# Per-subject linear map, top-two expert routing, and shared and expert feed-forward layers

A Trainium2 kernel in raw Bass, and a series of changes to it. Each change is traced through the code, then its result is given.

The kernel handles 4096 tokens as 32 tiles of 128 rows: a per-subject map gives each tile's rows, PE transposes them and computes gate logits, and top-two routing follows. The front work on tiles 4 to 31 is interleaved with the first four blocks of a shared FFN's first part; the experts run next and the shared FFN's second part last. Feed-forward matrix products split both operands into high and low F32R halves and sum three passes in PSUM. The SP queue loads and stores, GpSimd selects maps and gathers rows, ScalarE writes high halves and activations, and VectorE writes low halves and evacuates banks. Each engine runs its own instruction stream, and explicit semaphores order everything between the engines.

## The inputs

The reference program's inputs, by name, type and shape:

~~~text
x: float32 [64, 64, 512]
itok_B_0_7: int32 [64]
L0_cond_weights: float32 [8, 64, 64]
L0_ffn_gate_w: float32 [8, 512]
L0_ffn_expert_fc1: float32 [8, 352, 512]
L0_ffn_expert_fc2: float32 [8, 352, 512]
L0_ffn_expert_proj: float32 [8, 512, 352]
L0_ffn_shared_fc1: float32 [1408, 512]
L0_ffn_shared_fc2: float32 [1408, 512]
L0_ffn_shared_proj: float32 [512, 1408]
L0_ffn_shared_gate_w: float32 [1, 512]
~~~

## The kernel

This version passes the check below. Parts that the changes do not touch are left out, as marked.

~~~python
from contextlib import ExitStack
import concourse.bass as bass
from concourse import mybir
ALU = mybir.AluOpType
ACT = mybir.ActivationFunctionType
AX_X = mybir.AxisListType.X
F32 = mybir.dt.float32
F32R = mybir.dt.float32r
BF16 = mybir.dt.bfloat16
I32 = mybir.dt.int32
U32 = mybir.dt.uint32
P = 128
BATCH, CIN, C = 64, 64, 512
DOUT = 64
NSUB = 8
TOKENS = BATCH * DOUT
TILES = TOKENS // P
LEAD = 4
SLOTS = 8
FULL = (TILES - LEAD) // SLOTS
LAST = (TILES - LEAD) % SLOTS
KC = C // P
E = 8
F = 352
FCH = [(0, 128), (128, 128), (256, 96)]
FS = 1408
SCH = FS // P
PARTS = [list(range(0, 5)), list(range(5, 11))]
REGION = [[0, 1, 2, 3, 4], [3, 4, 5, 0, 1, 2]]
RAW12 = [[0, 1, 2, 3, 4], [3, 4, 0, 1, 2, 3]]
RAWP = [[0, 1, 2, 3, 4], [3, 4, 0, 1, 2, 5]]
EARLY = [2, 3]
BT = 4
BLOCKS = TILES // BT
BN = BT * P
TS = 256
HALVES = 2 * TOKENS // P + E - 1
WHOLE = 2 * TOKENS // TS
SINGLE = HALVES - 2 * WHOLE
XT = WHOLE + SINGLE
GROUPS = SINGLE - 1
TAIL = 2 + 4 * GROUPS + 2
KEYS = []
# ... lines 44 to 51 left out
CHOICES = 2 * TILES
GRP = 8
THR = TOKENS // TS
BIG = -3.0e38
CONST = {}
# ... lines 57 to 61 left out
NCONST = _at
def build_program(nc, x, subj, cond_w, gates, ew12, ewp, sw12, swp, consts, out):
    xf_dram = nc.dram_tensor("xf_rows", (TOKENS, C), F32, kind="Internal").ap()
    xt_dram = nc.dram_tensor("xf_transposed", (TILES, P, C), F32, kind="Internal").ap()
    part_dram = nc.dram_tensor("partial_rows", (TOKENS, C), F32, kind="Internal").ap()
    slot_dram = nc.dram_tensor("slot_rows", (HALVES * P, C), F32, kind="Internal").ap()
# ... lines 68 to 70 left out
    with ctx:
        def sb(name, shape, dt):
            return ctx.enter_context(nc.sbuf_tensor(name, shape, dt))
        def sem(name):
            return ctx.enter_context(nc.semaphore(name))
# ... lines 76 to 96 left out
        w12_lo = sb("w12_lo", [P, 6144], F32R)
        wp_hi = sb("wp_hi", [P, 3072], F32R)
        wp_lo = sb("wp_lo", [P, 3072], F32R)
        h_hi = sb("h_hi", [P, 6, BN], F32R)
        h_lo = sb("h_lo", [P, 6, BN], F32R)
        raw12 = sb("raw12", [P, 5632], F32)
        rawp = sb("rawp", [P, 3072], F32)
        g_sb = sb("g_sb", [P, 1024], F32)
        h_sb = sb("h_sb", [P, 1024], F32)
        picked = sb("picked", [P, 2, 2, C], F32)
        x_tiles = picked[:, :, :, :].rearrange("p a b c -> p (a b) c")
        xt = sb("xt", [P, 2, KC, P], F32)
        xt_in = sb("xt_in", [P, BT, C], F32)
# ... lines 110 to 140 left out
        def const(name, parts=P):
            a, n = CONST[name]
            return cst[0:parts, a:a + n]
        ident = const("ident")
        bank_t = [ctx.enter_context(nc.psum_tensor(f"bank_t{i}", [P, 512], F32)) for i in range(2)]
        bank_o = [ctx.enter_context(nc.psum_tensor(f"bank_o{i}", [P, 512], F32)) for i in range(2)]
        bank_h = [ctx.enter_context(nc.psum_tensor(f"bank_h{i}", [P, 512], F32)) for i in range(4)]
        lead_bank = bank_t + bank_o
        consts_in = sem("consts_in")
        ident_in = sem("ident_in")
        gate_w_in = sem("gate_w_in")
        fx_loaded = [sem(f"fx_loaded{i}") for i in range(4)]
        maps_in = sem("maps_in")
        map_zeroed = sem("map_zeroed")
        lead_hi = sem("lead_hi")
        first_w_hi = sem("first_w_hi")
        map_ready = sem("map_ready")
        cond_done = sem("cond_done")
        frow_ready = sem("frow_ready")
        frow_stored = [sem(f"frow_stored{i}") for i in range(4)]
        ft_done = sem("ft_done")
        fxt_stored = [sem(f"fxt_stored{i}") for i in range(2)]
        fxt_ready = sem("fxt_ready")
        routed = sem("routed")
# ... lines 165 to 170 left out
        ranks_done = sem("ranks_done")
        ranks_kept = sem("ranks_kept")
        ids_ready = sem("ids_ready")
        ids_used = sem("ids_used")
        routing_done = sem("routing_done")
        def x_count(n, b):
            return b + (1, KC)[n]
        def xt_chunk(k):
            return xt_in[:, :, k * P:(k + 1) * P]
        def chunk(x, k):
            return x[:, k, :].rearrange("p (r t) -> p r t", r=BT)
        class Ffn:
            def __init__(self, n):
# ... lines 184 to 206 left out
        def at_least(eng, s, value):
            if not isinstance(value, int) or value > 0:
                eng.wait_ge(s, value)
        def all_xf_stored(eng):
            for u in range(4):
                eng.wait_ge(frow_stored[u], 16 * (TILES // 4))
        def all_y_stored(eng):
            for u in range(2):
                eng.wait_ge(y_stored[u], 16 * ((XT + 1 - u) // 2))
# ... lines 216 to 228 left out
        PIECES = KC + len(FCH)
        block = ctx.enter_context(nc.Block())
        @block.sync
        def _(sp):
            def front_load(t, u):
                sp.dma_start(x_tiles[:, u, :], x_rows[bass.ds(t * P, P), :]).then_inc(fx_loaded[u], 16)
            def front_store(t, u):
                sp.wait_ge(frow_ready, t + 1)
                sp.dma_start(xf_dram[bass.ds(t * P, P), :], rows[:, u, :]).then_inc(frow_stored[u], 16)
            def front_store_xt(t, u):
                sp.wait_ge(fxt_ready, t + 1)
                sp.dma_start(xt_dram[bass.ds(t, 1), :, :].rearrange("t p n -> (t p) n"),
                             xt[:, u, :, :].rearrange("p k t -> p (k t)")).then_inc(fxt_stored[u], 16)
            def lead_store(t):
                front_store(t, t)
                sp.wait_ge(fxt_ready, t + 1)
                sp.dma_start(xt_dram[t], xt_in[:, t, :]).then_inc(fxt_stored[t % 2], 16)
            def front_slot(t, k, load, follows=True):
                if follows:
                    front_store_xt(t - 1, (k - 1) % 2)
                if load:
                    sp.wait_ge(cond_done, t + 1)
                    front_load(t + 4, k % 4)
                front_store(t, k % 4)
            sp.dma_start(subj_sb[:, :], subj).then_inc(maps_in, 16)
            for k in range(2):
                sp.dma_start(maps[64 * k:64 * k + 64, :, :], cond_w.rearrange("s c d -> c s d")).then_inc(maps_in, 16)
            front_load(0, 0)
            sp.dma_start(cst[:, 0:P], consts[:, 0:P]).then_inc(ident_in, 16)
            for t in range(1, 4):
                front_load(t, t)
            def load_raw(n, q):
                f, ch = shared[n], PARTS[n][q]
                up, down = RAW12[n][q], RAWP[n][q]
                sp.dma_start(raw12[:, up * 1024:(up + 1) * 1024], sw12[ch]).then_inc(f.raw_loaded[q], 16)
                sp.dma_start(rawp[:, down * 512:(down + 1) * 512], swp[ch]).then_inc(f.raw_loaded[q], 16)
            def load_xt(n, b):
                sp.dma_start(xt_in[:, :, :], xt_dram[bass.ds(b * BT, BT), :, :].rearrange("r p n -> p r n")
                             ).then_inc(shared[n].rows_loaded[0], 16)
            def load_res(n, b):
                sp.dma_start(res[:, :, :], (x_rows, part_dram)[n][bass.ds(b * BN, BN), :].rearrange("(r p) c -> p r c", p=P)
                             ).then_inc(res_loaded[n], 16)
            def store_res(n, b):
                sp.wait_ge(shared[n].o_kept, BT * (b + 1))
                sp.dma_start((part_dram, out_rows)[n][bass.ds(b * BN, BN), :].rearrange("(r p) c -> p r c", p=P),
                             res[:, :, :]).then_inc(res_stored[n], 16)
            def shared_step(n, b):
                sp.wait_ge(shared[n].x_lo, x_count(n, b))
                load_xt(n, b + 1)
                store_res(n, b)
                sp.wait_ge(res_stored[n], 16 * (b + 1))
                load_res(n, b + 1)
            def front_step(b, slots):
                first = isinstance(b, int) and b == 0
                for k in range(slots):
                    front_slot(LEAD + SLOTS * b + k, k, slots == SLOTS, not first or k > 0)
                    if k == (4 if first else 1):
                        sp.wait_ge(shared[0].x_lo, b + 1)
                        if first:
                            sp.wait_ge(routed, LEAD)
                        for u in range(2):
                            sp.wait_ge(fxt_stored[u], 16 * (2 * b + 4))
                        load_xt(0, b + 1)
                if slots < SLOTS:
# ... lines 293 to 296 left out
            load_raw(0, 0)
            sp.dma_start(gate_w[:, :, :], gates).then_inc(gate_w_in, 16)
            for t in range(4):
                sp.wait_ge(cond_done, t + 1)
                front_load(t + 4, t)
                if t == 0:
# ... lines 303 to 318 left out
            def load_expert(i, u):
                e = sp.value_load(tile_expert[0:1, bass.ds(i, 1)], min_val=0, max_val=E - 1)
                sp.dma_start(raw12[:, u * 2816:(u + 1) * 2816], ew12[bass.ds(e, 1), :, :].rearrange("e p n -> (e p) n")
                             ).then_inc(ex.raw_loaded[u], 16)
                w = ewp[bass.ds(e, 1), :, :].rearrange("e f c -> (e f) c")
                sp.dma_start(rawp[:, u * 1536:u * 1536 + 1024].rearrange("p (k c) -> p k c", k=2),
                             w[0:256, :].rearrange("(k p) c -> p k c", p=P)).then_inc(ex.raw_loaded[u], 16)
                sp.dma_start(rawp[0:96, u * 1536 + 1024:(u + 1) * 1536], w[256:F, :]).then_inc(ex.raw_loaded[u], 16)
            sp.wait_ge(routing_done, 1)
            sp.wait_ge(shared[0].w_lo, 2 * len(PARTS[0]))
            load_expert(0, 0)
            load_expert(1, 1)
            sp.wait_ge(shared[0].x_lo, BLOCKS)
            load_xt(1, 0)
            store_res(0, BLOCKS - 1)
            def store_whole(i, q, u):
                sp.wait_ge(ex.o_kept, 2 * (i + 1))
                sp.dma_start(slot_dram[bass.ds(q * TS, TS), :].rearrange("(r p) c -> p r c", p=P),
                             res[:, 2 * u:2 * u + 2, :]).then_inc(y_stored[u], 16)
            def next_load(i, u):
                sp.wait_ge(ex.w_lo, PIECES * (i + 1))
                load_expert(i + 2, u)
            def whole_step(i, q, u):
                next_load(i, u)
                store_whole(i, q, u)
            def single_and_whole(i, g, q):
                next_load(i, 0)
                next_load(i + 1, 1)
                sp.wait_ge(ex.o_kept, 2 * (i + 1))
                sp.dma_start(slot_dram[bass.ds((2 * WHOLE + g) * P, P), :], res[:, 0, :]).then_inc(y_stored[0], 16)
                store_whole(i + 1, q, 1)
            for u in range(2):
# ... lines 351 to 359 left out
            whole_step(XT - 3, XT - 3 - SINGLE, 0)
            sp.wait_ge(ex.w_lo, PIECES * (XT - 1))
            for q in range(2):
                load_raw(1, q)
            sp.wait_ge(ex.w_lo, PIECES * XT)
            for q in range(2, 5):
                load_raw(1, q)
            store_whole(XT - 2, XT - 2 - SINGLE, 1)
            sp.wait_ge(shared[1].w_lo, 1)
            load_raw(1, 5)
            store_whole(XT - 1, XT - 1 - SINGLE, 0)
            sp.wait_ge(res_stored[0], 16 * BLOCKS)
            all_y_stored(sp)
            load_res(1, 0)
            with sp.Fori(0, BLOCKS - 1) as b:
                shared_step(1, b)
            for r in range(BT):
                t = TILES - BT + r
                sp.wait_ge(shared[1].o_kept, t + 1)
                sp.dma_start(out_rows[t * P:(t + 1) * P, :], res[:, r, :]).then_inc(res_stored[1], 16)
            sp.wait_ge(res_stored[1], 16 * (BLOCKS - 1 + BT))
        @block.gpsimd
        def _(pool):
            nc.gpsimd.memset(wblk[:, :, :], 0.0).then_inc(map_zeroed, 1)
            pool.wait_ge(map_zeroed, 1)
            pool.wait_ge(maps_in, 48)
            def front_maps(t, u):
                at_least(pool, cond_done, t - 3)
                for k in range(2):
                    s = pool.value_load(subj_sb[0:1, bass.ds(2 * t + k, 1)], min_val=0, max_val=NSUB - 1)
                    c = slice(64 * k, 64 * k + 64)
                    nc.gpsimd.tensor_copy(wblk[c, u, c], maps[c, bass.ds(s, 1), :].rearrange("p s d -> p (s d)")
                                          ).then_inc(map_ready, 1)
            for t in range(4):
                front_maps(t, t)
            with pool.Fori(1, TILES // 4) as it:
                for u in range(4):
                    front_maps(4 * it + u, u)
            pool.wait_ge(routing_done, 1)
            all_xf_stored(pool)
            def gather_rows(i, u, block, blocks=2):
                at_least(pool, ex.t_done, 2 * i - 2)
                nc.gpsimd.tensor_copy(idx_stage[:, 2 * u:2 * u + blocks], token_of[:, bass.ds(block, blocks)])
                pool.drain()
                for r in range(blocks):
                    s = 2 * u + r
                    pool.indirect_dma_start(rows[:, s, :], None, xf_dram,
                                            bass.IndirectOffsetOnAxis(idx_stage[:, s:s + 1].bitcast(U32), 0),
                                            ).then_inc(ex.rows_loaded[u], 16)
            for u in range(2):
                gather_rows(u, u, 2 * u)
            with pool.Fori(0, GROUPS) as g:
                gather_rows(2 + 4 * g, 0, 2 * WHOLE + g, 1)
                for c in range(1, 4):
                    gather_rows(2 + 4 * g + c, c % 2, 2 * (1 + 3 * g + c))
            gather_rows(TAIL - 2, 0, HALVES - 1, 1)
            gather_rows(TAIL - 1, 1, 2 * (TAIL - 1 - SINGLE))
            with pool.Fori(0, (XT - 1 - TAIL) // 2) as it:
                for u in range(2):
                    gather_rows(TAIL + 2 * it + u, u, 2 * (TAIL - SINGLE + u) + 4 * it)
            gather_rows(XT - 1, 0, 2 * (WHOLE - 1))
            all_y_stored(pool)
            def gather_slots(t, u):
                at_least(pool, picked_used, t - 1)
                nc.gpsimd.tensor_copy(idx_stage[:, 2 * u:2 * u + 2], slot_of[:, :, bass.ds(t, 1)].rearrange("p a b -> p (a b)"))
                pool.drain()
                for k in range(2):
                    pool.indirect_dma_start(picked[:, u, k, :], None, slot_dram,
                                            bass.IndirectOffsetOnAxis(idx_stage[:, 2 * u + k:2 * u + k + 1].bitcast(U32), 0),
                                            ).then_inc(picked_in[u], 16)
            pool.wait_ge(ex.rows_loaded[0], 32 * ((XT + 1) // 2) - 16 * SINGLE)
            gather_slots(0, 0)
            gather_slots(1, 1)
            with pool.Fori(1, TILES // 2) as it:
                for u in range(2):
                    gather_slots(2 * it + u, u)
        @block.tensor
        def _(pe):
            def front_map(t, k, bank, loads):
                pe.wait_ge(fx_loaded[k % 4], 16 * loads)
                pe.wait_ge(map_ready, 2 * (t + 1))
                pe.matmul(bank[:, :], wblk[:, k % 4, :], x_tiles[:, k % 4, :], start=True, stop=True).then_inc(cond_done, 1)
            def front_transpose(t, k, c, bank):
                if c == 0:
                    pe.wait_ge(frow_ready, t + 1)
                    if not (isinstance(t, int) and t < LEAD):
                        pe.wait_ge(fxt_ready, t)
                m = pe.transpose(bank[:, c * P:(c + 1) * P], rows[:, k % 4, c * P:(c + 1) * P], ident)
                if c == KC - 1:
                    m.then_inc(ft_done, 1)
            def front_route(t, k, c, bank, source=None):
                if c == 0:
                    pe.wait_ge(fxt_ready, t + 1)
                    if not (isinstance(t, int) and t < 2):
                        pe.wait_ge(logits_kept, t)
                m = pe.matmul(bank[:, 0:E + 1], xt[:, k % 2, c, :] if source is None else source, gate_w[:, c, :], start=(c == 0), stop=(c == KC - 1))
                if c == KC - 1:
                    m.then_inc(routed, 1)
            for t in range(LEAD):
                front_map(t, t, bank_h[t], 1)
            pe.wait_ge(ident_in, 16)
            for t in range(LEAD):
                for c in range(KC):
                    front_transpose(t, t, c, lead_bank[t])
            pe.wait_ge(gate_w_in, 16)
            pe.wait_ge(frow_ready, LEAD)
            for t in range(2):
                for c in range(KC):
                    front_route(t, t, c, bank_h[2 + t], xt_in[:, t, c * P:(c + 1) * P])
            def front_piece(b, k, c, bank, slots):
                t = LEAD + SLOTS * b + k
                lead = isinstance(b, int) and b == 0
                if k <= slots and not (lead and k == 0):
                    front_transpose(t - 1, k - 1, c, bank_t[1])
                if k <= slots + 1:
                    front_route(t - 2, k - 2, c, bank, xt_in[:, t - 2, c * P:(c + 1) * P] if lead and k < 2 else None)
            def front_slot_map(b, k):
                t = LEAD + SLOTS * b + k
                pe.wait_ge(frow_ready, t)
                front_map(t, k, bank_t[0], 2 * b + (LEAD + k) // 4 + 1)
            def transpose_rows(f, n, r, source, ks=range(KC), counts=1):
                if 0 in ks:
                    at_least(pe, f.x_lo, n + r - 1)
                for k in ks:
                    m = pe.transpose(bank_t[r % 2][:, k * P:(k + 1) * P], source[:, k * P:(k + 1) * P], ident)
                if KC - 1 in ks:
                    m.then_inc(f.t_done, counts)
            def product(dst, stat, moving, first, last, small=None):
                (sh, sl), (mh, ml) = stat, moving
                for i, (a, m) in enumerate(((sh, mh), (sh, ml), (sl, mh))):
                    mm = pe.matmul(dst, a, m, start=(first and i == 0), stop=(last and i == 2))
                    if small:
                        small(i)
                return mm
            def shared_stage1(n, b, between=None, front=0):
                f, chunks = shared[n], len(PARTS[n])
                in_pieces = n == 1 and isinstance(b, int) and b == 0
                if not in_pieces:
                    pe.wait_ge(f.x_lo, x_count(n, b))
                for j in range(chunks):
                    if isinstance(b, int) and b == 0:
                        pe.wait_ge(f.w_lo, 2 * j + 1)
                    if front:
                        if j == 1:
                            pe.wait_ge(logits_kept, LEAD + SLOTS * b - 2)
                    last = max(q for q in range(-2, j) if q % chunks % 2 == j % 2)
                    at_least(pe, f.h_mul, b * chunks + last + 1)
                    for h in range(2):
                        if front and (j, h) == (0, 1):
                            at_least(pe, f.o_kept, BT * b)
                        for k in range(KC):
                            if in_pieces and (j, h) == (0, 0):
                                pe.wait_ge(f.x_lo, k + 1)
                            a = REGION[n][j] * 1024 + k * 256 + h * P
                            m = product(bank_h[2 * (j % 2) + h][:, :], (w12_hi[:, a:a + P], w12_lo[:, a:a + P]),
                                        (x_hi[:, k, :], x_lo[:, k, :]), k == 0, k == KC - 1)
                            if h == 1 and k == KC - 1:
                                m.then_inc(f.h_full, 1)
                            if h == 1 and front:
                                front_piece(b, j, k, bank_o[1], front)
                    if j < front:
                        front_slot_map(b, j)
                    if between:
                        between(j)
            def shared_row(n, b, r, front=0):
                f, chunks = shared[n], len(PARTS[n])
                at_least(pe, f.o_kept, b * BT + r - 1)
                if front and r == 1:
                    pe.wait_ge(logits_kept, LEAD + SLOTS * b + 3)
                for j in range(chunks):
                    if r == 0:
                        pe.wait_ge(f.h_lo, b * chunks + j + 1)
                        if isinstance(b, int) and b == 0:
                            pe.wait_ge(f.w_lo, 2 * j + 2)
                    c = slice(r * P, (r + 1) * P)
                    w = slice(REGION[n][j] * 512, (REGION[n][j] + 1) * 512)
# ... lines 536 to 539 left out
                    if front and r < 3 and j >= 1:
                        if r == 0 and j == 1:
                            pe.wait_ge(f.h_mul, b * chunks + chunks - 1)
                        front_piece(b, chunks + r, j - 1, bank_h[3], front)
                if r < 3 and chunks + r < front:
                    front_slot_map(b, chunks + r)
            def shared_step(n, b, between=None, after_row=None, front=0):
                shared_stage1(n, b, between, front)
                for r in range(BT):
                    shared_row(n, b, r, front)
                    if after_row:
                        after_row(r)
            def rank_products():
                both = both_bf[:, :, :].rearrange("p e t -> p (e t)")
                pe.wait_ge(both_ready, 1)
                pe.matmul(bank_t[0][:, 0:E * TILES], before_bf[:, :], both, start=True, stop=True)
                pe.matmul(bank_t[1][:, 0:E * TILES], ones_bf[:, :], both, start=True, stop=True).then_inc(ranks_done, 1)
# ... lines 557 to 565 left out
            def at(steps):
                return lambda j: [step() for step in steps.get(j, [])]
            def table(g):
                return [lambda: slot_table(g)]
# ... lines 570 to 584 left out
            def up_product(i, u, j, h, k, start, stop):
                f0, fn = FCH[j]
                a = u * 2816 + k * 2 * F + h * F + f0
                return product(bank_h[j][0:fn, h * TS:(h + 1) * TS], (w12_hi[:, a:a + fn], w12_lo[:, a:a + fn]),
                               (x_hi[:, k, 0:TS], x_lo[:, k, 0:TS]), start, stop)
# ... lines 590 to 595 left out
            def expert_stage1(i, u):
                pe.wait_ge(ex.x_lo, 2 * (i + 1))
                pe.wait_ge(ex.w_lo, PIECES * i + KC)
                for j in range(3):
                    whole_chunk(i, u, j)
# ... lines 601 to 612 left out
                            def small(pas, at=3 * (2 * r + k)):
                                q = at + pas
                                if ks != (2,) and q < row_tiles * KC:
                                    transpose_rows(ex, 2 * (i + 1), q // KC, rows[:, 2 * (1 - u) + q // KC, :], (q % KC,),
                                                   3 - row_tiles)
# ... lines 618 to 621 left out
            def whole_step(i, u, loaded, row_tiles=2):
                expert_stage1(i, u)
                pe.wait_ge(ex.rows_loaded[1 - u], loaded)
                expert_stage2(i, u, row_tiles)
# ... lines 626 to 631 left out
                        def small(pas, at=3 * k):
                            q = at + pas
                            if h == 0 and q < 2 * KC:
                                transpose_rows(ex, 2 * (i + 1), q // KC, rows[:, 2 + q // KC, :], (q % KC,))
# ... lines 636 to 638 left out
            def single_transpose(i, g):
                pe.wait_ge(ex.h_mul, 3 * (i + 1))
                for j, (f0, fn) in enumerate(FCH):
                    m = pe.transpose(bank_h[3][0:fn, j * P:(j + 1) * P], h_sb[:, f0:f0 + fn], ident)
                m.then_inc(single_turned, 1)
# ... lines 644 to 652 left out
            def single_and_whole(i, g, loaded, loaded_next):
# ... lines 654 to 656 left out
                for k in range(KC):
                    pe.wait_ge(ex.w_lo, PIECES * (i + 1) + k + 1)
                    for j in range(2):
                        for h in range(2):
                            m = up_product(i + 1, 1, j, h, k, k == 0 and h == 0, k == KC - 1 and h == 1)
                        if k == KC - 1:
                            m.then_inc(ex.h_full, 1)
                    if k == 0:
                        single_transpose(i, g)
# ... lines 666 to 692 left out
        def _(act):
            copy = lambda o, i: nc.scalar.activation(o, i, ACT.Copy)
            def front_rows(t, k, bank, stores):
                act.wait_ge(cond_done, t + 1)
                if not (isinstance(stores, int) and stores == 0):
                    act.wait_ge(frow_stored[k % 4], 16 * stores)
                    act.wait_ge(ft_done, t - 3)
                copy(rows[:, k % 4, :], bank[:, :]).then_inc(frow_ready, 1)
            def front_slot(b, k):
                front_rows(LEAD + SLOTS * b + k, k, bank_t[0], 2 * b + (LEAD + k) // 4)
            def split_xt(n, b):
                f = shared[n]
                act.wait_ge(f.rows_loaded[0], 16 * (b + n))
                copy(x_hi[:, :, :].rearrange("p k (r t) -> p r k t", r=BT),
                     xt_in[:, :, :].rearrange("p r (k t) -> p r k t", k=KC)).then_inc(f.x_hi, 1)
            def split_x(f, n, r):
                act.wait_ge(f.t_done, n + r + 1)
                copy(x_hi[:, :, r * P:(r + 1) * P], bank_t[r % 2][:, :].rearrange("p (k t) -> p k t", k=KC)
                     ).then_inc(f.x_hi, 1)
            def split_shared(n, q, part=(0, 1)):
                act.wait_ge(shared[n].raw_loaded[q], 32)
                pieces = list(shared_pieces(n, q))
                for k in part:
                    raw, hi, _ = pieces[k]
                    copy(hi, raw).then_inc(shared[n].w_hi, 1)
            def gates(n, b, ahead=0, front=0):
                f, chunks = shared[n], len(PARTS[n])
                for j in range(chunks):
                    if ahead and j + ahead < chunks:
                        split_shared(n, j + ahead)
                    act.wait_ge(f.h_full, b * chunks + j + 1)
                    nc.scalar.activation(g_sb[:, (j % 2) * BN:(j % 2 + 1) * BN], bank_h[2 * (j % 2)][:, :], ACT.Silu
                                         ).then_inc(f.g_ready, 1)
                    if j < front:
                        front_slot(b, j)
            def block_gate(b):
                rest = isinstance(b, int) and b == FULL + 1
                act.wait_ge(logits_kept, TILES if rest else BT * (b + 1))
                ts = slice(b * BT, TILES) if rest else bass.ds(b * BT, BT)
                nc.scalar.activation(s_gate[:, ts], logits[:, E, ts], ACT.Sigmoid).then_inc(gate_ready, 1)
            def shared_step(n, b, ahead=0, front=0, gate=True):
                gates(n, b, ahead, front)
                if n == 0 and gate:
                    block_gate(b)
                late = SLOTS - 1 if front == SLOTS else len(PARTS[0])
                for k in range(len(PARTS[0]), late):
                    front_slot(b, k)
                split_xt(n, b + 1)
                for k in range(late, front):
                    front_slot(b, k)
            def routing_exps():
                act.wait_ge(shifted, 1)
                nc.scalar.activation(tmp[:, :, :], tmp[:, :, :], ACT.Exp).then_inc(exps, 1)
                nc.scalar.activation(small[:, 2, :], small[:, 2, :], ACT.Exp).then_inc(exps, 1)
            for t in range(LEAD):
                front_rows(t, t, bank_h[t], 0)
            for t in range(LEAD):
                act.wait_ge(fxt_ready, t + 1)
                copy(x_hi[:, :, t * P:(t + 1) * P], xt_in[:, t, :].rearrange("p (k t) -> p k t", k=KC)
                     ).then_inc(lead_hi, 1)
            split_shared(0, 0, (1,))
            split_shared(0, 1)
            shared_step(0, 0, EARLY[0], SLOTS)
            with act.Fori(1, FULL) as b:
                shared_step(0, b, front=SLOTS)
            shared_step(0, FULL, front=LAST)
            shared_step(0, FULL + 1)
            routing_exps()
            with act.Fori(FULL + 2, BLOCKS - 1) as b:
                shared_step(0, b, gate=False)
            gates(0, BLOCKS - 1)
            def split_w(i, u, part):
                pieces = list(expert_pieces(u))
                for k in part:
                    raw, hi, _ = pieces[k]
                    copy(hi, raw).then_inc(ex.w_hi, 1)
            def w_waits(i, u, loads):
                act.wait_ge(ex.raw_loaded[u], 48 * loads)
                at_least(act, ex.o_full, 2 * (i - 1))
            def keep_y(i, u, stores):
                for r in range(2):
                    act.wait_ge(ex.o_full, 2 * i + r + 1)
                    if not (isinstance(stores, int) and stores == 0):
                        act.wait_ge(y_stored[u], 16 * stores)
                    elif r == 0:
                        act.wait_ge(res_stored[0], 16 * BLOCKS)
                    copy(res[:, 2 * u + r, :], bank_o[r][:, :]).then_inc(ex.o_kept, 1)
            def expert_gate(i, j):
                fn = FCH[j][1]
                act.wait_ge(ex.h_full, 3 * i + j + 1)
                nc.scalar.activation(g_sb[0:fn, j * TS:(j + 1) * TS], bank_h[j][0:fn, 0:TS], ACT.Silu).then_inc(ex.g_ready, 1)
            def whole_step(i, u, it, gate_first=False, row_tiles=2):
                for j in range(3):
                    if gate_first:
                        expert_gate(i, j)
                    if j == 0:
                        w_waits(i + 1, 1 - u, it + 1 + u)
                    split_w(i + 1, 1 - u, (2 * j, 2 * j + 1))
                    if not gate_first:
                        expert_gate(i, j)
                if row_tiles == 1:
                    act.wait_ge(ex.t_done, 2 * (i + 2))
                    copy(x_hi[:, :, TS:TS + P], bank_t[0][:, :].rearrange("p (k t) -> p k t", k=KC)).then_inc(ex.x_hi, 2)
                else:
                    for r in range(2):
# ... lines 798 to 840 left out
            with act.Fori(TAIL // 2, (XT - 1) // 2) as it:
                for u in range(2):
                    whole_step(2 * it + u, u, it)
            act.wait_ge(ex.o_full, 2 * (XT - 1))
            for j in range(3):
                if j < 2:
                    split_shared(1, j)
                expert_gate(XT - 1, j)
            act.wait_ge(shared[1].rows_loaded[0], 16)
            for k in range(KC):
                copy(chunk(x_hi, k), xt_chunk(k)).then_inc(shared[1].x_hi, 1)
            split_shared(1, 2)
            keep_y(XT - 1, 0, (XT - 1) // 2)
# ... lines 854 to 858 left out
        def _(dve):
            steps = [0]
            def link(ins):
                steps[0] += 1
                ins.then_inc(dve_step, 1)
                dve.wait_ge(dve_step, steps[0])
            def front_xt(t, k, bank, stores):
                dve.wait_ge(ft_done, t + 1)
                at_least(dve, routed, t - 1)
                if not (isinstance(stores, int) and stores == 0):
                    dve.wait_ge(fxt_stored[k % 2], 16 * stores)
                nc.vector.tensor_copy(xt[:, k % 2, :, :], bank[:, :].rearrange("p (k t) -> p k t", k=KC)
                                      ).then_inc(fxt_ready, 1)
            def front_logits(t, bank):
                dve.wait_ge(routed, t + 1)
                nc.vector.tensor_copy(logits[:, :, bass.ds(t, 1)].rearrange("p e t -> p (e t)"), bank[:, 0:E + 1]
                                      ).then_inc(logits_kept, 1)
            def front_slot(b, k, slots):
                t = LEAD + SLOTS * b + k
                if k <= slots and not (isinstance(b, int) and b == 0 and k == 0):
                    front_xt(t - 1, k - 1, bank_t[1], 4 * b + (LEAD + k - 1) // 2)
                if k <= slots + 1:
                    front_logits(t - 2, bank_o[1] if k < len(PARTS[0]) else bank_h[3])
            lg = logits[:, 0:E, :]
            rev = const("rev").rearrange("p (e t) -> p e t", e=E)
            (prev, cnt, tiles, pairs, over, upto, first, odd, odd_upto, odd_first, limit, base, jump, shift, zero) = (
                percnt[:, k, :] for k in range(15))
            def over_e(a):
                return a.rearrange("p e t -> p t e")
            def spread(a):
                return a.unsqueeze(1).to_broadcast([P, E, TILES])
            def by_expert(a):
                return a.unsqueeze(2).to_broadcast([P, E, TILES])
            def flat(a):
                return a.rearrange("p e t -> p (e t)")
# ... lines 894 to 899 left out
            def route_first():
                top(lg, small[:, 0, :], top1)
                link(nc.vector.scalar_tensor_tensor(out=rest[:, :, :], in0=top1[:, :, :], scalar=BIG, in1=lg,
                                                    op0=ALU.mult, op1=ALU.add))
            def route_second():
                top(rest[:, :, :], small[:, 1, :], top2)
                nc.vector.tensor_tensor(both_bf[:, :, :], top1[:, :, :], top2[:, :, :], ALU.add).then_inc(both_ready, 1)
                nc.vector.tensor_tensor(small[:, 2, :], small[:, 1, :], small[:, 0, :], ALU.subtract)
                nc.vector.tensor_tensor(tmp[:, :, :], lg, spread(small[:, 0, :]), ALU.subtract).then_inc(shifted, 1)
            def route_weights():
                dve.wait_ge(exps, 2)
# ... lines 911 to 915 left out
            def expert_starts():
                dve.wait_ge(ranks_done, 1)
                nc.vector.tensor_copy(flat(rest), bank_t[0][:, 0:E * TILES])
                nc.vector.tensor_copy(flat(total), bank_t[1][:, 0:E * TILES]).then_inc(ranks_kept, 1)
                dve.wait_ge(ranks_kept, 1)
                link(nc.vector.tensor_tensor_scan(out=flat(scan), data0=flat(total), data1=flat(tmp), initial=0.0,
# ... lines 922 to 990 left out
            def hidden(f, n, j, fn, width, bank2, tok):
# ... lines 992 to 994 left out
                dve.wait_ge(f.h_mul, n + 1)
                nc.vector.tensor_copy(h_hi[0:fn, j, 0:width], h_sb[0:fn, g]).then_inc(f.h_hi, 1)
                dve.wait_ge(f.h_hi, n + 1)
                nc.vector.tensor_tensor(h_lo[0:fn, j, 0:width], h_sb[0:fn, g], h_hi[0:fn, j, 0:width], ALU.subtract
                                        ).then_inc(f.h_lo, 1)
            def rest_x(f, n, r):
                dve.wait_ge(f.x_hi, n + 1)
                c = slice(r * P, (r + 1) * P)
                nc.vector.tensor_tensor(x_lo[:, :, c], bank_t[r % 2][:, :].rearrange("p (k t) -> p k t", k=KC),
                                        x_hi[:, :, c], ALU.subtract).then_inc(f.x_lo, 1)
            def split_shared(n, q, part=(0, 1)):
                pieces = list(shared_pieces(n, q))
                for k in part:
                    raw, hi, lo = pieces[k]
                    dve.wait_ge(shared[n].w_hi, 2 * q + k + n)
                    nc.vector.tensor_tensor(lo, raw, hi, ALU.subtract).then_inc(shared[n].w_lo, 1)
            def rest_xt(n, b):
                dve.wait_ge(shared[n].x_hi, x_count(n, b) - (n == 0))
                nc.vector.tensor_tensor(x_lo[:, :, :].rearrange("p k (r t) -> p r k t", r=BT),
                                        xt_in[:, :, :].rearrange("p r (k t) -> p r k t", k=KC),
                                        x_hi[:, :, :].rearrange("p k (r t) -> p r k t", r=BT), ALU.subtract
                                        ).then_inc(shared[n].x_lo, 1)
            def hiddens(n, b, ahead=0, between=None, front=0):
                f, chunks = shared[n], len(PARTS[n])
                for j in range(chunks):
                    if ahead and j + ahead < chunks:
                        split_shared(n, j + ahead)
                    if front:
                        front_slot(b, j, front)
                    hidden(f, b * chunks + j, j, P, BN, bank_h[2 * (j % 2) + 1][:, :], j % 2)
                    if between:
                        between(j)
# ... lines 1027 to 1038 left out
            def shared_tail(n, b, front=0):
                if n == 0 and not (isinstance(b, int) and b > FULL + 1):
                    dve.wait_ge(gate_ready, b + 1)
                dve.wait_ge(res_loaded[n], 16 * (b + 1))
                for r in range(BT):
                    if front and r < 3:
                        front_slot(b, len(PARTS[0]) + r, front)
                    row_sum(n, b, r)
                    if r == (2 if front == SLOTS else 0):
                        rest_xt(n, b + 1)
            def steps_of(at):
                return lambda j: at[j]() if j in at else None
            dve.wait_ge(shared[0].raw_loaded[0], 32)
            raw, hi, lo = next(shared_pieces(0, 0))
            nc.vector.tensor_copy(hi, raw).then_inc(first_w_hi, 1)
            dve.wait_ge(first_w_hi, 1)
            nc.vector.tensor_tensor(lo, raw, hi, ALU.subtract).then_inc(shared[0].w_lo, 1)
            for t in range(LEAD):
                dve.wait_ge(ft_done, t + 1)
                nc.vector.tensor_copy(xt_in[:, t, :], lead_bank[t][:, :]).then_inc(fxt_ready, 1)
            for t in range(LEAD):
                dve.wait_ge(lead_hi, t + 1)
                c = slice(t * P, (t + 1) * P)
                lo = nc.vector.tensor_tensor(x_lo[:, :, c], xt_in[:, t, :].rearrange("p (k t) -> p k t", k=KC),
                                             x_hi[:, :, c], ALU.subtract)
            lo.then_inc(shared[0].x_lo, 1)
            for t in range(2):
                front_logits(t, bank_h[2 + t])
            split_shared(0, 0, (1,))
            split_shared(0, 1)
            hiddens(0, 0, EARLY[0], front=SLOTS)
            shared_tail(0, 0, front=SLOTS)
            with dve.Fori(1, FULL) as b:
                hiddens(0, b, front=SLOTS)
                shared_tail(0, b, front=SLOTS)
            hiddens(0, FULL, front=LAST)
# ... lines 1075 to 1093 left out
            def split_w(i, u, part):
                pieces = list(expert_pieces(u))
                for k in part:
                    raw, hi, lo = pieces[k]
                    dve.wait_ge(ex.w_hi, PIECES * i + k + 1)
                    nc.vector.tensor_tensor(lo, raw, hi, ALU.subtract).then_inc(ex.w_lo, 1)
            def expert_hidden(i, j):
                fn = FCH[j][1]
                hidden(ex, 3 * i + j, j, fn, TS, bank_h[j][0:fn, TS:2 * TS], j)
            def whole_step(i, u, hidden_first=False, row_tiles=2):
# ... lines 1104 to 1109 left out
                if row_tiles == 1:
                    dve.wait_ge(ex.x_hi, 2 * (i + 2))
                    nc.vector.tensor_tensor(x_lo[:, :, TS:TS + P], bank_t[0][:, :].rearrange("p (k t) -> p k t", k=KC),
                                            x_hi[:, :, TS:TS + P], ALU.subtract).then_inc(ex.x_lo, 2)
# ... lines 1114 to 1177 left out
def constants():
    import numpy as np
    c = {
        "ident": np.eye(P),
        "before": np.triu(np.ones((P, P)), 1),
        "rev": np.tile(np.repeat(E - np.arange(E), TILES), (P, 1)),
        "col": np.tile(np.arange(P), (P, 1)),
        "pidx": np.arange(P)[:, None],
        "choice_tile": np.tile(np.arange(CHOICES) % TILES, (P, 1)),
        "thr": np.tile(np.arange(THR) * TS, (P, 1)),
        "key": np.tile(np.array(KEYS), (P, 1)),
        "single_key": np.tile(HALVES - 1 - np.array(KEYS), (P, 1)),
    }
    return np.ascontiguousarray(np.concatenate([c[k] for k in CONST], axis=1).astype(np.float32))
def kernel(x, itok_B_0_7, L0_cond_weights, L0_ffn_gate_w, L0_ffn_expert_fc1, L0_ffn_expert_fc2, L0_ffn_expert_proj,
# ... lines 1193 to 1213 left out
    for name, a in arrays.items():
        a = np.ascontiguousarray(a)
        sent[name] = a
        aps.append(nc.dram_tensor(name, a.shape, mb.dt.from_np(a.dtype), kind="ExternalInput").ap())
    out = nc.dram_tensor("out", (BATCH, DOUT, C), mb.dt.float32, kind="ExternalOutput").ap()
# ... lines 1219 to 1222 left out
~~~

## The check

Each version is built for the chip and then run in the instruction-level simulator with its race detector on. The run must end, and the outputs must be finite and agree with the reference within bounds. A version can fail by a data race (a PSUM bank conflict among them), a semaphore race, a deadlock, NaN or inf, wrong values, a read of memory that it has not written, or a refusal by the build. The simulator fills memory that was never written with NaN and refuses most reads of bytes that still belong to an earlier tile.

## Change 1, to the kernel above

~~~diff
--- before.py
+++ after.py
@@ -100,6 +100,10 @@
         h_hi = sb("h_hi", [P, 6, BN], F32R)
         h_lo = sb("h_lo", [P, 6, BN], F32R)
         raw12 = sb("raw12", [P, 5632], F32)
+        fx_hi_at = [w12_hi[:, 5120 + u * C:5120 + (u + 1) * C] for u in range(2)]
+        fx_lo_at = [w12_lo[:, 5120 + u * C:5120 + (u + 1) * C] for u in range(2)]
+        maps_hi, maps_lo = (h[:, 5, :].rearrange("p (s d) -> p s d", s=NSUB) for h in (h_hi, h_lo))
+        blk_hi, blk_lo = (w[:, 2560:3072].rearrange("p (u n) -> p u n", u=4) for w in (wp_hi, wp_lo))
         rawp = sb("rawp", [P, 3072], F32)
         g_sb = sb("g_sb", [P, 1024], F32)
         h_sb = sb("h_sb", [P, 1024], F32)
@@ -155,6 +159,10 @@
         lead_hi = sem("lead_hi")
         first_w_hi = sem("first_w_hi")
         map_ready = sem("map_ready")
+        maps_split = sem("maps_split")
+        blk_ready = sem("blk_ready")
+        fx_hi = sem("fx_hi")
+        fx_lo = sem("fx_lo")
         cond_done = sem("cond_done")
         frow_ready = sem("frow_ready")
         frow_stored = [sem(f"frow_stored{i}") for i in range(4)]
@@ -383,18 +391,33 @@
             nc.gpsimd.memset(wblk[:, :, :], 0.0).then_inc(map_zeroed, 1)
             pool.wait_ge(map_zeroed, 1)
             pool.wait_ge(maps_in, 48)
-            def front_maps(t, u):
+            def front_maps(t, u, split=True):
                 at_least(pool, cond_done, t - 3)
                 for k in range(2):
                     s = pool.value_load(subj_sb[0:1, bass.ds(2 * t + k, 1)], min_val=0, max_val=NSUB - 1)
                     c = slice(64 * k, 64 * k + 64)
                     nc.gpsimd.tensor_copy(wblk[c, u, c], maps[c, bass.ds(s, 1), :].rearrange("p s d -> p (s d)")
                                           ).then_inc(map_ready, 1)
-            for t in range(4):
+            for t in range(LEAD):
                 front_maps(t, t)
+            pool.wait_ge(map_ready, 2 * LEAD)
+            nc.gpsimd.memset(wp_hi[:, 2560:3072].bitcast(F32), 0.0).then_inc(map_zeroed, 1)
+            nc.gpsimd.memset(wp_lo[:, 2560:3072].bitcast(F32), 0.0).then_inc(map_zeroed, 1)
+            nc.gpsimd.tensor_copy(maps_hi[:, :, :], maps[:, :, :]).then_inc(maps_split, 1)
+            pool.wait_ge(maps_split, 1)
+            nc.gpsimd.tensor_tensor(maps_lo[:, :, :], maps[:, :, :], maps_hi[:, :, :], ALU.subtract).then_inc(maps_split, 1)
+            pool.wait_ge(maps_split, 2)
+            pool.wait_ge(map_zeroed, 3)
             with pool.Fori(1, TILES // 4) as it:
                 for u in range(4):
-                    front_maps(4 * it + u, u)
+                    t = 4 * it + u
+                    pool.wait_ge(cond_done, t - 3)
+                    for k in range(2):
+                        s = pool.value_load(subj_sb[0:1, bass.ds(2 * t + k, 1)], min_val=0, max_val=NSUB - 1)
+                        c = slice(64 * k, 64 * k + 64)
+                        for block, source in ((blk_hi, maps_hi), (blk_lo, maps_lo)):
+                            nc.gpsimd.tensor_copy(block[c, u, c], source[c, bass.ds(s, 1), :].rearrange("p s d -> p (s d)")
+                                                  ).then_inc(blk_ready, 1)
             pool.wait_ge(routing_done, 1)
             all_xf_stored(pool)
             def gather_rows(i, u, block, blocks=2):
@@ -435,8 +458,8 @@
                     gather_slots(2 * it + u, u)
         @block.tensor
         def _(pe):
-            def front_map(t, k, bank, loads):
-                pe.wait_ge(fx_loaded[k % 4], 16 * loads)
+            def front_map(t, k, bank):
+                pe.wait_ge(fx_loaded[k % 4], 16)
                 pe.wait_ge(map_ready, 2 * (t + 1))
                 pe.matmul(bank[:, :], wblk[:, k % 4, :], x_tiles[:, k % 4, :], start=True, stop=True).then_inc(cond_done, 1)
             def front_transpose(t, k, c, bank):
@@ -456,7 +479,7 @@
                 if c == KC - 1:
                     m.then_inc(routed, 1)
             for t in range(LEAD):
-                front_map(t, t, bank_h[t], 1)
+                front_map(t, t, bank_h[t])
             pe.wait_ge(ident_in, 16)
             for t in range(LEAD):
                 for c in range(KC):
@@ -476,7 +499,10 @@
             def front_slot_map(b, k):
                 t = LEAD + SLOTS * b + k
                 pe.wait_ge(frow_ready, t)
-                front_map(t, k, bank_t[0], 2 * b + (LEAD + k) // 4 + 1)
+                pe.wait_ge(blk_ready, 4 * (t - LEAD + 1))
+                pe.wait_ge(fx_lo, t - LEAD + 1)
+                product(bank_t[0][:, :], (blk_hi[:, k % 4, :], blk_lo[:, k % 4, :]), (fx_hi_at[k % 2], fx_lo_at[k % 2]), True, True
+                        ).then_inc(cond_done, 1)
             def transpose_rows(f, n, r, source, ks=range(KC), counts=1):
                 if 0 in ks:
                     at_least(pe, f.x_lo, n + r - 1)
@@ -698,8 +724,13 @@
                     act.wait_ge(frow_stored[k % 4], 16 * stores)
                     act.wait_ge(ft_done, t - 3)
                 copy(rows[:, k % 4, :], bank[:, :]).then_inc(frow_ready, 1)
+            def split_fx(t, k, loads):
+                act.wait_ge(fx_loaded[k % 4], 16 * loads)
+                copy(fx_hi_at[k % 2], x_tiles[:, k % 4, :]).then_inc(fx_hi, 1)
             def front_slot(b, k):
                 front_rows(LEAD + SLOTS * b + k, k, bank_t[0], 2 * b + (LEAD + k) // 4)
+                if not (isinstance(b, int) and b == FULL and k == LAST - 1):
+                    split_fx(LEAD + SLOTS * b + k + 1, k + 1, 2 * b + (LEAD + k + 1) // 4 + 1)
             def split_xt(n, b):
                 f = shared[n]
                 act.wait_ge(f.rows_loaded[0], 16 * (b + n))
@@ -751,6 +782,7 @@
                 copy(x_hi[:, :, t * P:(t + 1) * P], xt_in[:, t, :].rearrange("p (k t) -> p k t", k=KC)
                      ).then_inc(lead_hi, 1)
             split_shared(0, 0, (1,))
+            split_fx(LEAD, 0, 2)
             split_shared(0, 1)
             shared_step(0, 0, EARLY[0], SLOTS)
             with act.Fori(1, FULL) as b:
@@ -875,6 +907,10 @@
                                       ).then_inc(logits_kept, 1)
             def front_slot(b, k, slots):
                 t = LEAD + SLOTS * b + k
+                if k < slots:
+                    dve.wait_ge(fx_hi, t - LEAD + 1)
+                    nc.vector.tensor_tensor(fx_lo_at[k % 2], x_tiles[:, k % 4, :], fx_hi_at[k % 2], ALU.subtract
+                                            ).then_inc(fx_lo, 1)
                 if k <= slots and not (isinstance(b, int) and b == 0 and k == 0):
                     front_xt(t - 1, k - 1, bank_t[1], 4 * b + (LEAD + k - 1) // 2)
                 if k <= slots + 1:
~~~

After the four lead tiles, the subject-map matmul becomes a three-pass `product` over high and low F32R halves, which GpSimd, ScalarE and VectorE write into reused columns. Two things are to be checked: whether the columns under `fx_hi_at`, `fx_lo_at`, `maps_hi` and `blk_hi` stay free until the last `front_slot_map`, and whether `fx_hi`, `fx_lo` and `blk_ready` order every tile's halves without a circular wait.

Part 0 has five chunks and `REGION[0]` is 0 to 4, so `a = REGION[n][j] * 1024 + k * 256 + h * P` stays below 5120, its `wp_hi` slices stay below 2560, and `hidden` writes `h_hi` slots 0 to 4. The new views start at 5120, 2560 and slot 5. The last `front_slot_map` is tile 31, in block 3. ScalarE emits `split_w` only after `gates(0, BLOCKS - 1)`, which waits for `h_full` 40. VectorE's `split_w` waits for `ex.w_hi`, and slot 5 is next written in the experts' `single_and_whole`, which ScalarE also emits only after those `gates`. The Trainium skill's page on PSUM says matmuls complete in program order, so tile 31 is finished by then.

For tile t, PE waits for `blk_ready` 4(t − 3) and `fx_lo` t − 3, and VectorE waits for `fx_hi` t − 3. ScalarE makes that split after `front_rows` of tile t − 1, which needs `cond_done` t. Tile 4 comes from `split_fx(LEAD, 0, 2)`, which needs only a load. Each of these waits leads to an earlier tile, and so back to that start or to a lead tile. The same `cond_done` t frees the column slot last read by tile t − 2, and GpSimd's `cond_done` t − 3 frees its four-deep slot.

Verdict: it passes the check.

Result: the version passed the check.

## Change 2, on top of change 1

~~~diff
--- before.py
+++ after.py
@@ -391,7 +391,7 @@
             nc.gpsimd.memset(wblk[:, :, :], 0.0).then_inc(map_zeroed, 1)
             pool.wait_ge(map_zeroed, 1)
             pool.wait_ge(maps_in, 48)
-            def front_maps(t, u, split=True):
+            def front_maps(t, u):
                 at_least(pool, cond_done, t - 3)
                 for k in range(2):
                     s = pool.value_load(subj_sb[0:1, bass.ds(2 * t + k, 1)], min_val=0, max_val=NSUB - 1)
@@ -782,7 +782,6 @@
                 copy(x_hi[:, :, t * P:(t + 1) * P], xt_in[:, t, :].rearrange("p (k t) -> p k t", k=KC)
                      ).then_inc(lead_hi, 1)
             split_shared(0, 0, (1,))
-            split_fx(LEAD, 0, 2)
             split_shared(0, 1)
             shared_step(0, 0, EARLY[0], SLOTS)
             with act.Fori(1, FULL) as b:
~~~

The change drops the `split` parameter of `front_maps` and removes ScalarE's call `split_fx(LEAD, 0, 2)` ahead of the first shared block. Two things are to be checked: whether `fx_hi` can reach 1 before VectorE's `front_slot(0, 0, SLOTS)` and PE's `front_slot_map(0, 0)` need it, and whether `fx_hi_at[0]` holds tile `LEAD` when the first `product` reads it.

`fx_hi` is incremented only inside `split_fx`. With the early call gone, ScalarE's first `split_fx` stands in `front_slot(0, 0)`, behind `front_rows` of tile 4, which begins with `act.wait_ge(cond_done, t + 1)`, a wait for 5. The four lead calls of `front_map` bring `cond_done` to 4. The fifth increment sits on the `product` of PE's `front_slot_map(0, 0)`, behind `pe.wait_ge(fx_lo, t - LEAD + 1)`, a wait for 1. The only increment of `fx_lo` is in VectorE's `front_slot`, behind `dve.wait_ge(fx_hi, t - LEAD + 1)`, also a wait for 1. So ScalarE waits for PE, PE for VectorE and VectorE for ScalarE, with `fx_hi` and `fx_lo` both at 0.

The first remaining call is `split_fx(5, 1, 2)`, which writes `fx_hi_at[1]`. Nothing would place tile 4's high half in `fx_hi_at[0]`, which is a second fault. It is not reached, because the `product` that reads that slot stands behind the `fx_lo` wait. The dropped `split` parameter is read nowhere in the body of `front_maps`.

Verdict: it deadlocks.

Result: the version deadlocked.

~~~text
DeadlockException: Deadlock detected!
simulate(): machine quiescent with 19 timeline(s) still parked — deadlock:
  core 0 I-1716: parked on DeviceAcquire { device: Engine { engine: PE, component: WAIT_STAGE }, role: OTHER, parts: DeviceParts { mask: 65535, mode: 0 } }
  core 0 I-1716: parked on SemWait { wait: SyncWait { sync_type: semaphore, id: 115, ant_name: Some("fx_lo"), wait_mode: sem_ge_imm, wait_value: Some(1), wait_reg: None }, receive_overhead_ns: 29 }
  core 0 I-1717: parked on DeviceAcquire { device: Engine { engine: PE, component: WAIT_STAGE }, role: OTHER, parts: DeviceParts { mask: 65535, mode: 0 } }
  core 0 I-1718: parked on DeviceAcquire { device: Engine { engine: PE, component: WAIT_STAGE }, role: OTHER, parts: DeviceParts { mask: 65535, mode: 0 } }
[cut]
~~~

## Change 3, on top of change 1

This one passes the check and is taken as given; some later changes start from it.

~~~diff
--- before.py
+++ after.py
@@ -391,7 +391,7 @@
             nc.gpsimd.memset(wblk[:, :, :], 0.0).then_inc(map_zeroed, 1)
             pool.wait_ge(map_zeroed, 1)
             pool.wait_ge(maps_in, 48)
-            def front_maps(t, u, split=True):
+            def front_maps(t, u):
                 at_least(pool, cond_done, t - 3)
                 for k in range(2):
                     s = pool.value_load(subj_sb[0:1, bass.ds(2 * t + k, 1)], min_val=0, max_val=NSUB - 1)
~~~

## Change 4, on top of change 3

~~~diff
--- before.py
+++ after.py
@@ -157,6 +157,7 @@
         maps_in = sem("maps_in")
         map_zeroed = sem("map_zeroed")
         lead_hi = sem("lead_hi")
+        lead_lo = sem("lead_lo")
         first_w_hi = sem("first_w_hi")
         map_ready = sem("map_ready")
         maps_split = sem("maps_split")
@@ -182,7 +183,7 @@
         ids_used = sem("ids_used")
         routing_done = sem("routing_done")
         def x_count(n, b):
-            return b + (1, KC)[n]
+            return b + (0, KC)[n]
         def xt_chunk(k):
             return xt_in[:, :, k * P:(k + 1) * P]
         def chunk(x, k):
@@ -291,7 +292,10 @@
                 for k in range(slots):
                     front_slot(LEAD + SLOTS * b + k, k, slots == SLOTS, not first or k > 0)
                     if k == (4 if first else 1):
-                        sp.wait_ge(shared[0].x_lo, b + 1)
+                        if first:
+                            sp.wait_ge(lead_lo, LEAD)
+                        else:
+                            sp.wait_ge(shared[0].x_lo, b)
                         if first:
                             sp.wait_ge(routed, LEAD)
                         for u in range(2):
@@ -336,7 +340,7 @@
             sp.wait_ge(shared[0].w_lo, 2 * len(PARTS[0]))
             load_expert(0, 0)
             load_expert(1, 1)
-            sp.wait_ge(shared[0].x_lo, BLOCKS)
+            sp.wait_ge(shared[0].x_lo, BLOCKS - 1)
             load_xt(1, 0)
             store_res(0, BLOCKS - 1)
             def store_whole(i, q, u):
@@ -484,11 +488,6 @@
             for t in range(LEAD):
                 for c in range(KC):
                     front_transpose(t, t, c, lead_bank[t])
-            pe.wait_ge(gate_w_in, 16)
-            pe.wait_ge(frow_ready, LEAD)
-            for t in range(2):
-                for c in range(KC):
-                    front_route(t, t, c, bank_h[2 + t], xt_in[:, t, c * P:(c + 1) * P])
             def front_piece(b, k, c, bank, slots):
                 t = LEAD + SLOTS * b + k
                 lead = isinstance(b, int) and b == 0
@@ -517,12 +516,37 @@
                     if small:
                         small(i)
                 return mm
+            def first_chunk():
+                f = shared[0]
+                pe.wait_ge(frow_ready, LEAD)
+                pe.wait_ge(f.w_lo, 1)
+                for half in range(2):
+                    pe.wait_ge(lead_lo, 2 * half + 2)
+                    c = slice(half * 2 * P, (half + 1) * 2 * P)
+                    for h in range(2):
+                        for k in range(KC):
+                            a = k * 256 + h * P
+                            m = product(bank_h[h][:, c], (w12_hi[:, a:a + P], w12_lo[:, a:a + P]),
+                                        (x_hi[:, k, c], x_lo[:, k, c]), k == 0, k == KC - 1)
+                            if (half, h) == (1, 1):
+                                if k == KC - 1:
+                                    m.then_inc(f.h_full, 1)
+                                front_piece(0, 0, k, bank_o[1], SLOTS)
+                    if half == 0:
+                        pe.wait_ge(gate_w_in, 16)
+                        for t in range(2):
+                            for k in range(KC):
+                                front_route(t, t, k, bank_h[2 + t], xt_in[:, t, k * P:(k + 1) * P])
+                front_slot_map(0, 0)
             def shared_stage1(n, b, between=None, front=0):
                 f, chunks = shared[n], len(PARTS[n])
-                in_pieces = n == 1 and isinstance(b, int) and b == 0
-                if not in_pieces:
+                first = isinstance(b, int) and b == 0
+                in_pieces = first and n == 1
+                if not first:
                     pe.wait_ge(f.x_lo, x_count(n, b))
-                for j in range(chunks):
+                if first and n == 0:
+                    first_chunk()
+                for j in range(1 if first and n == 0 else 0, chunks):
                     if isinstance(b, int) and b == 0:
                         pe.wait_ge(f.w_lo, 2 * j + 1)
                     if front:
@@ -782,8 +806,8 @@
                 copy(x_hi[:, :, t * P:(t + 1) * P], xt_in[:, t, :].rearrange("p (k t) -> p k t", k=KC)
                      ).then_inc(lead_hi, 1)
             split_shared(0, 0, (1,))
+            split_shared(0, 1)
             split_fx(LEAD, 0, 2)
-            split_shared(0, 1)
             shared_step(0, 0, EARLY[0], SLOTS)
             with act.Fori(1, FULL) as b:
                 shared_step(0, b, front=SLOTS)
@@ -1045,7 +1069,7 @@
                     dve.wait_ge(shared[n].w_hi, 2 * q + k + n)
                     nc.vector.tensor_tensor(lo, raw, hi, ALU.subtract).then_inc(shared[n].w_lo, 1)
             def rest_xt(n, b):
-                dve.wait_ge(shared[n].x_hi, x_count(n, b) - (n == 0))
+                dve.wait_ge(shared[n].x_hi, x_count(n, b))
                 nc.vector.tensor_tensor(x_lo[:, :, :].rearrange("p k (r t) -> p r k t", r=BT),
                                         xt_in[:, :, :].rearrange("p r (k t) -> p r k t", k=KC),
                                         x_hi[:, :, :].rearrange("p k (r t) -> p r k t", r=BT), ALU.subtract
@@ -1089,19 +1113,20 @@
             nc.vector.tensor_copy(hi, raw).then_inc(first_w_hi, 1)
             dve.wait_ge(first_w_hi, 1)
             nc.vector.tensor_tensor(lo, raw, hi, ALU.subtract).then_inc(shared[0].w_lo, 1)
-            for t in range(LEAD):
-                dve.wait_ge(ft_done, t + 1)
-                nc.vector.tensor_copy(xt_in[:, t, :], lead_bank[t][:, :]).then_inc(fxt_ready, 1)
-            for t in range(LEAD):
-                dve.wait_ge(lead_hi, t + 1)
-                c = slice(t * P, (t + 1) * P)
-                lo = nc.vector.tensor_tensor(x_lo[:, :, c], xt_in[:, t, :].rearrange("p (k t) -> p k t", k=KC),
-                                             x_hi[:, :, c], ALU.subtract)
-            lo.then_inc(shared[0].x_lo, 1)
+            for t0 in range(0, LEAD, 2):
+                for t in (t0, t0 + 1):
+                    dve.wait_ge(ft_done, t + 1)
+                    nc.vector.tensor_copy(xt_in[:, t, :], lead_bank[t][:, :]).then_inc(fxt_ready, 1)
+                for t in (t0, t0 + 1):
+                    dve.wait_ge(lead_hi, t + 1)
+                    c = slice(t * P, (t + 1) * P)
+                    nc.vector.tensor_tensor(x_lo[:, :, c], xt_in[:, t, :].rearrange("p (k t) -> p k t", k=KC),
+                                            x_hi[:, :, c], ALU.subtract).then_inc(lead_lo, 1)
+            split_shared(0, 0, (1,))
+            split_shared(0, 1, (0,))
             for t in range(2):
                 front_logits(t, bank_h[2 + t])
-            split_shared(0, 0, (1,))
-            split_shared(0, 1)
+            split_shared(0, 1, (1,))
             hiddens(0, 0, EARLY[0], front=SLOTS)
             shared_tail(0, 0, front=SLOTS)
             with dve.Fori(1, FULL) as b:
~~~

The change computes the first shared chunk in two column halves gated by a new `lead_lo`, and shifts the block counts on `x_lo`. Two things are to be checked: whether the first half's sums in `bank_h[0]` and `bank_h[1]` survive the second half's `start=True`, and whether every wait on `shared[0].x_lo` and `shared[0].x_hi` matches counts that now begin at block 1.

Each `product` in `first_chunk` writes 256 of the 512 columns of `bank_h[h]`, one PSUM bank. Half 0 finishes both chains at `k == KC - 1` before half 1 starts. The Trainium skill's page on PSUM says a group's first matmul clears the bank's written bits, not its data. No later matmul of the chunk adds to columns 0 to 255, so their sums stay. ScalarE reads after `h_full` 1, raised by half 1's last product. `lead_lo` 2 and 4 follow `lead_hi` 2 and 4, so each half's inputs exist. Half 1's wait for `logits_kept` 2 needs `routed` 2, issued after half 0.

`split_xt(0, b)` and `rest_xt(0, b)`, for b from 1 to 7, now raise `x_hi` and `x_lo` to b. `x_count(0, b)` is b for PE, for `rest_xt` and for SP's `shared_step`. `front_step` asks for b, and the final load asks for `BLOCKS - 1`, 7. Block 0 uses `lead_lo` 4 on PE and on SP. For part 1 `x_count` stays b + 4, and the dropped `(n == 0)` was 0.

Verdict: it passes the check.

Result: the version passed the check.

## Change 5, to the kernel above

This one passes the check and is taken as given; a later change starts from it.

~~~diff
--- before.py
+++ after.py
@@ -155,6 +155,10 @@
         lead_hi = sem("lead_hi")
         first_w_hi = sem("first_w_hi")
         map_ready = sem("map_ready")
+        maps_split = sem("maps_split")
+        blk_ready = sem("blk_ready")
+        fx_hi = sem("fx_hi")
+        fx_lo = sem("fx_lo")
         cond_done = sem("cond_done")
         frow_ready = sem("frow_ready")
         frow_stored = [sem(f"frow_stored{i}") for i in range(4)]
~~~

## Change 6, on top of change 5

~~~diff
--- before.py
+++ after.py
@@ -153,6 +153,7 @@
         maps_in = sem("maps_in")
         map_zeroed = sem("map_zeroed")
         lead_hi = sem("lead_hi")
+        lead_lo = sem("lead_lo")
         first_w_hi = sem("first_w_hi")
         map_ready = sem("map_ready")
         maps_split = sem("maps_split")
@@ -178,7 +179,7 @@
         ids_used = sem("ids_used")
         routing_done = sem("routing_done")
         def x_count(n, b):
-            return b + (1, KC)[n]
+            return b + (0, KC)[n]
         def xt_chunk(k):
             return xt_in[:, :, k * P:(k + 1) * P]
         def chunk(x, k):
~~~

The change allocates a semaphore `lead_lo` and makes `x_count` return `b` instead of `b + 1` for the first shared part. Two things are to be checked: whether PE's wait on `x_lo` in `shared_stage1` still covers block `b`'s own `x_hi` and `x_lo`, and whether `rest_xt`'s wait on `x_hi` still covers the `split_xt` whose output it subtracts.

VectorE raises `shared[0].x_lo` to 1 after its four lead subtractions, each behind a `lead_hi` wait, and `rest_xt(0, b)` raises it to b + 1. Block b is therefore marked by b + 1, while `x_count` now returns b. For block 0, `pe.wait_ge(f.x_lo, x_count(n, b))` asks for 0 and passes at once. On ScalarE and VectorE, PE has otherwise waited for `frow_ready` 4, which is ScalarE's four row copies, for `fxt_ready` 2, which is VectorE's copies into `xt_in`, and for `w_lo` 1, which is a weight subtraction. None covers ScalarE's next copies, which write `x_hi` and raise `lead_hi`. The first `product` reads all 512 columns of `x_hi[:, 0, :]` unordered with the write of tile 0's columns.

`rest_xt(0, b + 1)` now waits for `x_hi` b, while `split_xt(0, b + 1)` raises it to b + 1, so that subtraction is unordered too. It is met later: `shared_tail(0, 0)` first waits for `gate_ready` 1, which `block_gate` raises after `gates` has waited for `h_full` 5, long past PE's first product.

Verdict: it fails with a data race.

Result: the version failed with a data race.

~~~text
RaceCondition: Single-core race (core 0)
READ(x_hi) without proper synchronization with prior op WRITE(x_hi) which is Activation instruction #5, but this READ is only synchronized with Activation instructions through #4.
Prior Instruction I-5513 : ACT Activation wait:S[fxt_ready]>=1 out=[dt.float32r@x_hi_set:[[2048, 128], [512, 4], [1, 128]]] in=[dt.float32@xt_in_set:[[2048, 128], [1, 512]], 0, 1, 0] func=ActivationFunctionType.Copy  update:S[lead_hi]++1
Current Instruction I-1643 :  PE Matmult wait:S[s0_w_lo]>=1 out=[dt.float32@bank_h0_set:[[512, 128], [1, 512]]] in=[dt.float32r@x_hi_set:[[2048, 128], [1, 512]], dt.float32r@w12_hi_set:[[6144, 128], [1, 128]]] start_tensor_calc=True stop_tensor_calc=False tile_size=(128, 128) tile_position=(0, 0) 
~~~

## Change 7, on top of change 3

~~~diff
--- before.py
+++ after.py
@@ -907,10 +907,6 @@
                                       ).then_inc(logits_kept, 1)
             def front_slot(b, k, slots):
                 t = LEAD + SLOTS * b + k
-                if k < slots:
-                    dve.wait_ge(fx_hi, t - LEAD + 1)
-                    nc.vector.tensor_tensor(fx_lo_at[k % 2], x_tiles[:, k % 4, :], fx_hi_at[k % 2], ALU.subtract
-                                            ).then_inc(fx_lo, 1)
                 if k <= slots and not (isinstance(b, int) and b == 0 and k == 0):
                     front_xt(t - 1, k - 1, bank_t[1], 4 * b + (LEAD + k - 1) // 2)
                 if k <= slots + 1:
~~~

The change removes from VectorE's `front_slot` the wait on `fx_hi` and the subtraction that writes `fx_lo_at` and increments `fx_lo`. Two things are to be checked: whether PE's wait on `fx_lo` in `front_slot_map` can still be met, and whether `fx_lo_at[k % 2]` holds the tile's low half when `product` reads it.

PE's `front_slot_map(0, 0)` maps tile 4 and waits at `pe.wait_ge(fx_lo, t - LEAD + 1)` for 1. The removed subtraction carried the only `.then_inc(fx_lo, 1)`, so the count stays 0 and PE stops there. Its `product`, which would raise `cond_done` from the lead tiles' 4 to 5, is never issued.

The other engines then stop behind it. ScalarE's `front_slot(0, 0)` waits in `front_rows` for `cond_done` 5, ahead of its `split_shared(0, 3)`, which `gates` calls at `j` 1. It has raised `shared[0].w_hi` by 1, 2 and 2, to 5. VectorE, no longer waiting on `fx_hi`, goes on to its own `split_shared(0, 3)`, which waits for `w_hi` 6. GpSimd has prepared tiles 4 to 7 and waits for `cond_done` 5 before tile 8. Each chain ends at PE's wait, which no engine can meet.

Nothing writes `fx_lo_at` either, so the pass `(sh, ml)` of that `product` would read columns without tile 4's low half. This second fault stays unreached, because the `fx_lo` wait comes first.

Verdict: it deadlocks.

Result: the version deadlocked.

~~~text
DeadlockException: Deadlock detected!
simulate(): machine quiescent with 13 timeline(s) still parked — deadlock:
  The program has branches, so an instruction said to be still to come may never run.
  Core 0: PE is stuck at I-1716 (Matmult, kernel.py:516): fx_lo (Sem115) is 0 and must be >= 1. Nothing found on this core adds to it.
  Core 0: PL is stuck at I-8188 (FusedRegOps, just before kernel.py:416): cond_done (Sem116) is 4 and must be >= 5. PE I-1718 (Matmult, kernel.py:516) would add 1, but comes 2 instructions after I-1716, where PE is stuck; 19 more instructions would add to it.
  Core 0: DVE is stuck at I-6453 (TensorTensor, kernel.py:1042): s0_w_hi (Sem144) is 5 and must be >= 6. ACT I-5611 (Activation, kernel.py:720) would add 1, but comes 3 instructions after I-5606, where ACT is stuck; 3 more instructions would add to it.
[cut]
~~~
